# A change to a kernel

A Trainium2 kernel in raw Bass. Each change is traced through the code before it is run; then its result is given, and at the end why.

## The inputs

From the reference program:

~~~python
kernel_name = 'mk_audio_tower_d1_tok_audfeat512_r4_3da636'
_drawn_inputs = setup_inputs
def setup_inputs(seed: int=0):
    np.random.seed(seed)
    _w = jnp.asarray
    def _rec_inputs():
        import jax
        import jax.numpy as jnp
        _rk = jax.random.key(seed)
        x = -0.000392918 + 0.999932 * jax.random.normal(jax.random.fold_in(_rk, 1), (64, 125, 128), jnp.float32)
        return x
    x = _rec_inputs()
    def _L0_tok_setup():
        import jax, jax.numpy as jnp
        import numpy as np
        from jax import lax
        B, T, D = (32, 256, 128)
        UNITS, WINDOW = (128, 3)
        key = jax.random.key(seed)
        k1, k2 = jax.random.split(key)
        x = jax.random.normal(k1, (B, T, D), dtype=jnp.float32)
        kernel = jax.random.normal(k2, (WINDOW, D, UNITS * 3), dtype=jnp.float32) * 0.05
        return {'x': x, 'kernel': kernel}
    _L0_tok_all = _L0_tok_setup()
    _L0_tok_in = {k: v for k, v in _L0_tok_all.items() if k in ('kernel',)}
    del _L0_tok_all
    def _L0_attn_setup():
        import jax, jax.numpy as jnp
        import numpy as np
        BATCH, SEQ, CH, ORDER = (4, 2048, 128, 64)
        def _rtf_kernel(A, B, L):
            C = A.shape[0]
            a = jnp.concatenate([jnp.ones((C, 1), A.dtype), A], axis=-1)
            a_f = jnp.fft.rfft(a, n=L, axis=-1)
            b_f = jnp.fft.rfft(B, n=L, axis=-1)
            return jnp.fft.irfft(b_f / a_f, n=L, axis=-1)
        key = jax.random.key(seed)
        k1, k2, k3 = jax.random.split(key, 3)
        x = jax.random.normal(k1, (BATCH, SEQ, CH), dtype=jnp.float32)
        A = 0.01 * jax.random.normal(k2, (CH, ORDER), dtype=jnp.float32)
        B = 0.01 * jax.random.normal(k3, (CH, ORDER), dtype=jnp.float32)
        h0 = jnp.zeros((1,), dtype=jnp.float32)
        return {'x': x, 'A': A, 'B': B, 'h0': h0}
    _L0_attn_all = _L0_attn_setup()
    _L0_attn_in = {k: v for k, v in _L0_attn_all.items() if k in ('A', 'B', 'h0')}
    del _L0_attn_all
    def _L0_ffn_setup():
        import jax, jax.numpy as jnp
        import numpy as np
        TOP_K = 2
        key = jax.random.key(seed)
        k1, k2, k3, k4 = jax.random.split(key, 4)
        B, S, D, F, E = (4, 128, 128, 512, 16)
        hidden_states = jax.random.normal(k1, (B, S, D), dtype=jnp.float32)
        gate_weight = jax.random.normal(k2, (E, D), dtype=jnp.float32) * 0.02
        w1 = jax.random.normal(k3, (E, F, D), dtype=jnp.float32) * 0.02
        w2 = jax.random.normal(k4, (E, D, F), dtype=jnp.float32) * 0.02
        return {'hidden_states': hidden_states, 'gate_weight': gate_weight, 'w1': w1, 'w2': w2}
    _L0_ffn_all = _L0_ffn_setup()
    _L0_ffn_in = {k: v for k, v in _L0_ffn_all.items() if k in ('gate_weight', 'w1', 'w2')}
    del _L0_ffn_all
    return {'x': x, 'L0_tok_kernel': _L0_tok_in['kernel'], 'L0_attn_A': _L0_attn_in['A'], 'L0_attn_B': _L0_attn_in['B'], 'L0_attn_h0': _L0_attn_in['h0'], 'L0_ffn_gate_weight': _L0_ffn_in['gate_weight'], 'L0_ffn_w1': _L0_ffn_in['w1'], 'L0_ffn_w2': _L0_ffn_in['w2']}
def setup_inputs(seed=0):
    import zlib
    import numpy as np
    out = dict(_drawn_inputs(seed))
    spreads = {}
    factors = {'L0_attn_A': 5.213}
    for name, (base, spread) in spreads.items():
        noise = np.random.default_rng([zlib.crc32(name.encode()), seed]).standard_normal(out[name].shape)
        drawn = base * np.exp(spread * noise) if base else spread * noise
        out[name] = jnp.asarray(drawn.astype(out[name].dtype))
    for name, factor in factors.items():
        out[name] = (out[name] * factor).astype(out[name].dtype)
    return out
~~~

## The kernel

This version passes the check below. Parts that the changes do not touch are left out, as marked.

~~~python
from contextlib import ExitStack
import numpy as np
import concourse.bass as bass
from concourse import mybir
FP32 = mybir.dt.float32
FP32R = mybir.dt.float32r
BF16 = mybir.dt.bfloat16
I32 = mybir.dt.int32
ALU = mybir.AluOpType
ACT = mybir.ActivationFunctionType
AX = mybir.AxisListType
B, TIN, D = 64, 125, 128
WIN = 3
T = TIN - WIN + 1
ORDER = 64
NF = T // 2 + 1
E, FF = 16, 512
EPS = 1e-5
CB = 4
NCH = B // CB
CW = CB * T
XW = CB * TIN
NV = XW - WIN + 1
XBUF = 4
CG = 8
NCG = D // CG
HP = 8
NHP = D // HP
HRES = 12
HLAG = 4
KROW = 256
WARM = 112
HB = 8
NHB = B // HB
QB = 16
NQ = B // QB
QW = QB * E
NORM_POOL = 8
NCHUNK = 2 * NQ
SLOT = 128
NTOK = B * T
NT = (2 * NTOK + E * (SLOT - 1)) // SLOT
UNROLL = 12
GG = 3
GSLOTS = 4
GBUF = GG * GSLOTS
# ... lines 47 to 53 stand in the diff
OG = 4
ON_ACT = 16
PER_Q = ON_ACT // OG
BITS = 8
assert NT % GG == 0 and UNROLL % GBUF == 0 and NT <= 256 and NA <= UNROLLED
def groups():
    last = NT - GG
    return [(n, GG) for n in range(0, last, GG)] + [(n, 1) for n in range(last, NT)]
GROUPS = groups()
EARLY_GROUPS = UNROLLED // GG
SPLIT = 112
EXPO = 32
BIAS = 2.0 ** 23
BIAS_HI = 0x4B000000 >> 7
TROW = 128
NEG = -3.0e38
ARENA = 10128
def match_table():
    s = np.arange(128)
    rows = [(2.0 * (s >> i & 1) - 1) / 2 ** i for i in range(7)]
    rows.append(sum(1.0 - (s >> i & 1) for i in range(7)) / 2 ** 24)
    t = np.zeros((128, OG, 128))
    for r in range(128):
        t[r, r // BITS % OG] = rows[r % BITS]
    return t.reshape(128, OG * 128)
def tables():
    n = np.arange(ORDER, dtype=np.float64)[:, None]
    k = np.arange(NF, dtype=np.float64)[None, :]
    w = 2 * np.pi * k / T
    m = np.arange(T, dtype=np.float64)[None, :]
    half = np.where(np.arange(NF) == 0, 1.0, 2.0)[:, None] / T
    ph = 2 * np.pi * k.T * (T - 1 - m) / T
    out = {
        "dft": np.concatenate([np.cos(w * n), -np.sin(w * n), np.cos(w * (n + 1)), -np.sin(w * (n + 1))], 1),
        "idft": np.concatenate([half * np.cos(ph), -half * np.sin(ph)], 1),
        "route": np.concatenate([
            np.tile(E - np.arange(E)[None, :], (128, 1)),
            (np.arange(128)[:, None] % E == np.arange(E)[None, :]) * 1.0,
            1 + np.arange(128)[:, None] / 128.0,
            2.0 ** (8 * np.arange(NCHUNK)[None, :] + np.arange(128)[:, None] // E - EXPO),
            np.arange(128)[:, None]], 1),
        "match": match_table(),
    }
    return {k: v.astype(np.float32) for k, v in out.items()}
def build(nc, x, wconv, fa, fb, h0, gate, w1, w2, dft, idft, route, match, out, kpad, table):
# ... lines 99 to 105 left out
    with ctx:
# ... lines 107 to 240 left out
        P = [pb(f"P{n}") for n in range(8)]
        PG, PX, PH, PR, PW = P[0:3], P[3], (P[4], P[5]), P[5:7], P[7]
        PK = (P[4], P[7], P[7], P[7])
        PT = P[4]
        PRT = P[5]
        XP = (P[0], P[1], P[2], P[3], P[6], P[7])
        total_at, base_at, count_at, eid_at = P[2][:, 400:401], P[2][:, 402:403], P[2][:, 384:384 + E], P[2][0:1, 408:408 + NB]
        W1_AT, MATCH_AT = {}, {}
        at_ring = 2 * NHB
        for part, q in ((range(0, 4), 0), (range(4, 7), 1), (range(7, E), 2), ((), 3)):
            for m in part:
                W1_AT[m], at_ring = at_ring, at_ring + 1
# ... lines 253 to 312 left out
        xn2_pool = sem("xn2_pool")
        logits_mm = sem("logits_mm")
        route_step = sem("route_step")
        mask_ready = sem("mask_ready")
        diff_ready = sem("diff_ready")
        wgt_ready = sem("wgt_ready")
        onehot = sem("onehot")
        bits_ready = sem("bits_ready")
        ring_read = sem("ring_read")
        ring_mm = sem("ring_mm")
        bits_mm = sem("bits_mm")
        bitsT_ready = sem("bitsT_ready")
        match_ok = sem("match_ok")
        esum_zero = sem("esum_zero")
        code_mm = sem("code_mm")
        idx_ready = sem("idx_ready")
        ends_ready = sem("ends_ready")
        eid_mm = sem("eid_mm")
        eid_ready = sem("eid_ready")
        gathered = [sem(f"gathered{n}") for n in range(EARLY_GROUPS)]
        g_transposed = sem("g_transposed")
        GT_ready = sem("GT_ready")
        expert_mm = sem("expert_mm")
        silu_done = sem("silu_done")
        esum_step = sem("esum_step")
        hsum_mm = sem("hsum_mm")
        y_step = sem("y_step")
        R_ready = sem("R_ready")
        RT_mm = sem("RT_mm")
        RT_high = sem("RT_high")
        mix_mm = sem("mix_mm")
        mixed = sem("mixed")
        RT_low = sem("RT_low")
        sum_high = sem("sum_high")
        sum_low = sem("sum_low")
        y_transposed = sem("y_transposed")
        yh_ready = sem("yh_ready")
        yl_ready = sem("yl_ready")
        xr = x.rearrange("(n b) t d -> n t b d", b=CB)
        w1r = w1.rearrange("e (q p) d -> p e q d", p=128)
        FILT_LAST = 12
        W1_FIRST = 12
# ... lines 355 to 361 stand in the diff
            return bass.AP(kpad.tensor, q * HP * KROW, [[1, 128], [KROW, HP], [1, T]])
        block = ctx.enter_context(nc.Block())
        @block.sync
        def _(sp):
            def load_x(c):
                for lo, hi in ((0, SPLIT), (SPLIT, TIN)):
                    sp.dma_start(xin[lo:hi, c % XBUF], xr[c, lo:hi]).then_inc(x_in[c % XBUF], 16)
            wr = wconv.rearrange("w d n -> d w n")
            def load_wk(g):
                sp.dma_start(wk[:, :, g * D:(g + 1) * D], wr[:, :, g * D:(g + 1) * D]).then_inc(wk_in[g], 16)
            load_x(0)
            load_wk(0)
            load_wk(1)
            load_x(1)
            load_wk(2)
            sp.dma_start(ab[:, 0], fa).then_inc(ab_in, 16)
            sp.dma_start(ab[:, 1], fb).then_inc(ab_in, 16)
            sp.dma_start(dft_sb[:], dft).then_inc(ab_in, 16)
            sp.dma_start(idft_sb[:], idft).then_inc(ab_in, 16)
            sp.dma_start(h0c[:], bass.AP(h0.tensor, 0, [[0, 128], [1, 1]])).then_inc(ab_in, 16)
            sp.dma_start(gate_in[:], gate).then_inc(ab_in, 16)
            for n in range(2, XBUF):
                load_x(n)
            sp.dma_start(route_sb[:], route).then_inc(const_in, 16)
            sp.dma_start(match_in[:], match).then_inc(const_in, 16)
            sp.wait_ge(pool_const, 1)
            sp.dma_start(table[0:TROW, :], zero[:, 0:D]).then_inc(zero_out, 16)
            sp.dma_start(bass.AP(table.tensor, (TROW + T) * D, [[TROW * D, B], [1, (TROW - T) * D]]),
                         zero[0:B, 0:(TROW - T) * D]).then_inc(zero_out, 16)
            def load_piece(q):
                if q >= 2:
                    sp.wait_ge(hank_ready, q - 1)
                sp.dma_start(stage[:, q % 2], hankel(q)).then_inc(stage_in[q % 2], 16)
            for c in range(2, NCH):
                if c + 2 < NCH:
                    sp.wait_ge(x_transposed, c + 3 - XBUF)
                    load_x(c + 2)
                if c == HLAG:
                    sp.wait_ge(kpad_out, 16)
                if c >= HLAG:
                    load_piece(c - HLAG)
            for q in range(NCH - HLAG, NHP):
# ... lines 404 to 416 left out
            def clear(m, lo, hi):
                sp.wait_ge(ring_mm, W1_AT[m] + 1)
# ... lines 419 to 429 left out
            sp.wait_ge(g_transposed, EARLY_GROUPS)
# ... lines 431 to 438 left out
        def _(pool):
# ... lines 440 to 460 left out
            with pool.Fori(0, NCH // 2) as i:
                for k in range(2):
                    rstd(i * 2 + k, k)
            pool.wait_ge(ident_ok, 1)
            nc.gpsimd.tensor_scalar(cmat[:], ident[:], 1.0 / D, None, ALU.subtract).then_inc(pool_const, 1)
            same8 = same_in.unsqueeze(1).to_broadcast([128, 8, E])
            pool.wait_ge(const_in, 32)
            nc.gpsimd.tensor_scalar(matchb[:], match_in[:], 1.0, None, ALU.mult).then_inc(match_ok, 1)
            nc.gpsimd.tensor_scalar(identb[:], ident[:], BIAS, None, ALU.mult)
            nc.gpsimd.tensor_tensor(samef[:].rearrange("p (b e) -> p b e", b=8), same8,
                                    onef[:].rearrange("p (b e) -> p b e", b=8), ALU.mult)
            nc.gpsimd.tensor_tensor(befb[:].rearrange("p (b e) -> p b e", b=8), same8,
                                    trib[:].rearrange("p (b e) -> p b e", b=8), ALU.mult)
            pool.affine_select(out=befe[:].rearrange("p (b e) -> p b e", b=8),
                               in_=onef[:].rearrange("p (b e) -> p b e", b=8), compare_op=ALU.is_gt, fill=0.0,
                               base=0, pattern=[[0, 8], [1, E]], channel_multiplier=-1)
            pool.memset(biasb[:], BIAS)
            pool.memset(below[:], -6.0)
            nc.gpsimd.tensor_scalar(rankb[:], rank_in, 1.0, None, ALU.mult).then_inc(pool_const, 1)
            def norms(g):
                pool.wait_ge(ve2_ready, g + 1)
                qb = slice(g * QB, (g + 1) * QB)
                nc.gpsimd.tensor_tensor(rs2[0:T, qb], ve2[0:T, qb], mhalf[0:T], ALU.pow).then_inc(rstd2, 1)
                pool.wait_ge(rstd2, g + 1)
                for b in range((g + 1) * QB - NORM_POOL, (g + 1) * QB):
                    a = nc.gpsimd.tensor_scalar(XN[0:T, b], H[0:T, b], mm2[0:T, 0, b:b + 1],
                                                rs2[0:T, b:b + 1], ALU.subtract, ALU.mult)
                a.then_inc(xn2_pool, 1)
            norms(0)
            for i in range(7):
                pool.memset(powers[:, i:i + 1], 2 ** i)
            pool.memset(powers[:, 7:8], 2 ** 24).then_inc(pool_const, 1)
            norms(1)
            norms(2)
            norms(3)
            def gather(n, g):
                pool.indirect_dma_start(
                    out=row_of(n), out_offset=None, in_=table[0:(QA * QB + 1) * TROW, :] if n < NA else table[:, :],
                    in_offset=bass.IndirectOffsetOnAxis(ap=idx[:, n:n + 1], axis=0),
                ).then_inc(gathered[g if g < EARLY_GROUPS else (g - EARLY_GROUPS) % GSLOTS], 16)
            pool.wait_ge(idx_ready, 1)
            pool.wait_ge(table_out[0], 2 * QA * 16)
            pool.wait_ge(zero_out, 32)
            for g, (first, count) in enumerate(GROUPS):
                if g >= EARLY_GROUPS + GSLOTS:
                    pool.wait_ge(g_transposed, g - GSLOTS + 1)
                for n in range(first, first + count):
                    if n == QA * QB:
                        pool.wait_ge(table_out[1], 2 * (NQ - QA) * 16)
                    if n == NA:
                        pool.wait_ge(idx_ready, 2)
                    gather(n, g)
            pool.wait_ge(esum_step, NT)
            for i, e in enumerate(in_parts):
                pool.wait_ge(sum_high, i + 1)
                if i >= 2:
                    pool.wait_ge(hsum_mm, in_parts[i - 2] + 1)
                nc.gpsimd.tensor_tensor(suml[:, i % 2], esum[:, e * FF:(e + 1) * FF], sumh[:, i % 2].bitcast(FP32),
                                        ALU.subtract).then_inc(sum_low, 1)
        @block.tensor
        def _(pe):
            def x_transposes(c, k, nth):
                pe.wait_ge(x_in[k], 32 * (nth + 1))
                if not (isinstance(c, int) and c == 0):
                    pe.wait_ge(xl_ready, c)
                for q in range(CB):
                    mm = nc.tensor.transpose(PX[:, q * TIN:(q + 1) * TIN], xin[0:TIN, k, q], ident[0:TIN, 0:TIN])
                mm.then_inc(x_transposed, 1)
            def gate_products(g, k, wpart, xpart, place):
                for w in range(WIN):
                    mm = nc.tensor.matmul(PG[g][:, 0:NV], wpart[:, w, g * D:(g + 1) * D], xpart[:, k, w:w + NV],
                                          start=(place == 0 and w == 0), stop=(place == 2 and w == WIN - 1))
                return mm
            def gates(c, k):
                pe.wait_ge(xl_ready, c + 1)
                for g in range(3):
                    if g == 2 and isinstance(c, int) and c == NCH - 1:
                        h_transposes(c - 1, (c - 1) % 2, False)
                    pe.wait_ge(gate_act, 3 * c - 3 + g + 1)
                    for place, (wpart, xpart) in enumerate(((wh, xh), (wh, xl), (wl, xh))):
                        mm = gate_products(g, k, wpart, xpart, place)
                    mm.then_inc(gate_mm, 1)
            def keep_warm(bank, n):
                for _ in range(n):
                    nc.tensor.matmul(bank[:, 0:128], onef[:], onef[:], start=True, stop=True)
            def h_transposes(c, k, first):
                pe.wait_ge(h_ready, c + 1)
                if not first:
                    pe.wait_ge(H_ready, c - 1)
                for q in range(CB):
                    mm = nc.tensor.transpose(PH[k][0:T, q * D:(q + 1) * D], hT[:, k, q * T:(q + 1) * T], ident[:])
                mm.then_inc(h_transposed, 1)
            def w1_transposes(m):
                e = (m + E // 2) % E
                pe.wait_ge(w1_in[m // (E // 2)], 16)
                pe.wait_ge(ring_read, W1_AT[m] - 1)
                for q in range(4):
                    mm = nc.tensor.transpose(PR[W1_AT[m] % 2][:, q * 128:(q + 1) * 128], w1raw[:, e, q], ident[:])
                mm.then_inc(ring_mm, 1)
            def logits(n):
                pe.wait_ge(ring_read, n + 1)
                bank, at = P[n // 4], (n % 4) * 64
# ... lines 563 to 566 left out
            def x2_transposes(n):
                if n >= 2:
                    pe.wait_ge(ring_read, n - 1)
# ... lines 570 to 581 left out
            def ranks(q):
# ... lines 583 to 585 left out
                for h in range(2):
                    mm = nc.tensor.matmul(P[q][:, h:h + 1], mask[0:T, q, h * 128:(h + 1) * 128], oneb[0:T, 0:1],
# ... lines 588 to 605 left out
                base = P[q][:, 4:6]
# ... lines 607 to 609 left out
                nc.tensor.matmul(P[q][:, 5:6], samef[:], cntP[:, 2 * q:2 * q + 1], start=False, stop=False)
                nc.tensor.matmul(base, befb[:], cntP[:, 2 * q:2 * q + 2], start=False, stop=True).then_inc(base_mm, 1)
            def picks(q):
                pe.wait_ge(OHc_ready, q + 1)
                for n in range(2 * QB):
                    if n >= ON_ACT:
                        pe.wait_ge(onehot, q * ((2 * QB - ON_ACT) // OB) + (n - ON_ACT) // OB + 1)
                    else:
                        pe.wait_ge(ring_read, MATCH_AT[q, n // OG] + 1)
                    b, k = n // 2, n % 2
                    nc.tensor.matmul(P[q][:, QW + b * E:QW + (b + 1) * E], ohl[q % 2][0:T, n],
# ... lines 621 to 627 left out
            def matches(q):
                pe.wait_ge(bitsT_ready, q + 1)
                for a in range(PER_Q):
                    at = MATCH_AT[q, a]
                    pe.wait_ge(ring_read, at - 1)
# ... lines 633 to 635 left out
            def pick_transposes(q):
                pe.wait_ge(V_ready, q + 1)
                for h in range(2):
                    mm = nc.tensor.transpose(P[q][:, h * 128:(h + 1) * 128], Vs[:, h * 128:(h + 1) * 128], ident[:])
# ... lines 640 to 702 left out
                    c = g * CG + j
                    n = WARM if j < CG - 1 else B
                    mm = nc.tensor.matmul(PG[g % 3][0:T, j * B:j * B + n], hank[0:T, c // HP % HRES, c % HP],
                                          XF[0:T, c * B:c * B + n], start=True, stop=True)
                mm.then_inc(conv_mm, 1)
            pe.wait_ge(H_added, NCG)
            pe.wait_ge(gateT_ready, 1)
            pe.wait_ge(pool_const, 4)
            def totals(nth, chunks):
                for c in range(chunks):
                    mm = nc.tensor.matmul(total_at, samef[:], cntP[:, c:c + 1], start=(c == 0), stop=(c == chunks - 1))
                mm.then_inc(total_mm, 1)
            def tile_base(nth):
                pe.wait_ge(tiles_ready, nth)
                nc.tensor.matmul(base_at, befe[:], tilesb[:, nth - 1:nth], start=True, stop=True).then_inc(tile_base_mm, 1)
            def tile_experts(nth, n):
                pe.wait_ge(ends_ready, nth)
                nc.tensor.matmul(eid_at[:, 0:n], onef[0:E - 1, 0:1], ends[:, 0:n], start=True, stop=True).then_inc(eid_mm, 1)
            def codes(nth, bank, HBs, chunks, before):
                pe.wait_ge(eid_ready, nth)
                for c in range(chunks):
                    pe.wait_ge(VT_ready, c + 1)
                    for k, part in enumerate((VTa, VTb)):
                        pe.wait_ge(HB_ready, before + 2 * c + k + 1)
                        mm = nc.tensor.matmul(bank[:, 0:HBs.shape[-1]], part[:, c], HBs[:, k, c],
                                              start=(c == 0 and k == 0), stop=(c == chunks - 1 and k == 1))
                mm.then_inc(code_mm, 1)
            def g_transposes(g, landed, sources):
                pe.wait_ge(landed[0], landed[1])
                if not (isinstance(g, int) and g < 1):
                    pe.wait_ge(GT_ready, g)
                for j, src in enumerate(sources):
                    mm = nc.tensor.transpose(PT[:, j * SLOT:(j + 1) * SLOT], src, ident[:])
                mm.then_inc(g_transposed, 1)
            def transposes_of(g):
                if g >= len(GROUPS):
                    return
                first, count = GROUPS[g]
                slot = g if g < EARLY_GROUPS else (g - EARLY_GROUPS) % GSLOTS
                users = [i for i in range(g + 1) if i == slot or (i >= EARLY_GROUPS and (i - EARLY_GROUPS) % GSLOTS == slot)]
                g_transposes(g, (gathered[slot], 16 * sum(GROUPS[i][1] for i in users)),
                             [row_of(n) for n in range(first, first + count)])
# ... lines 745 to 758 stand in the diff
                if n % UNROLL == 0:
                    last = min(n + UNROLL, NT)
                    pe.load(regs[0:last - n], eid[0:1, n:last])
                g = next(i for i, (first, count) in enumerate(GROUPS) if first <= n < first + count)
                pe.wait_ge(GT_ready, g + 1)
                j = n - GROUPS[g][0]
                expert(n, expert_bank(n), GTs[:, g % 2, j * SLOT:(j + 1) * SLOT], n % UNROLL)
            for q in range(3):
                quarter_logits(q)
            ranks(0)
            quarter_logits(3)
            ranks(1)
            totals(1, 2 * QA)
            for m in range(0, 4):
                w1_transposes(m)
            pe.wait_ge(match_ok, 1)
            bit_transposes(0)
            matches(0)
            tile_base(1)
            for m in range(4, 7):
                w1_transposes(m)
            picks(0)
            pick_transposes(0)
            bit_transposes(1)
            matches(1)
            tile_experts(1, NA)
            picks(1)
            pick_transposes(1)
            for m in range(7, 10):
                w1_transposes(m)
            codes(1, P[4], HBA, 2 * QA, 0)
# ... lines 790 to 810 stand in the diff
            for c in range(NCHUNK):
# ... lines 812 to 830 stand in the diff
                if n in RT_AT:
                    pe.wait_ge(R_ready, 1)
                    h = RT_AT.index(n)
                    if h == 0:
                        pe.wait_ge(ring_read, MATCH_AT[NQ - 1, PER_Q - 1] + 1)
                    else:
                        pe.wait_ge(RT_low, h)
                    for k in range(4):
                        b = (4 * h + k) * HB
                        mm = nc.tensor.transpose(PRT[:, k * T:(k + 1) * T],
                                                 L[0:T, b:b + HB].rearrange("p b e -> p (b e)"), ident[0:T, 0:T])
                    mm.then_inc(RT_mm, 1)
            with pe.Fori(UNROLLED // UNROLL, NT // UNROLL) as i:
                pe.load(regs, eid[0:1, bass.ds(i * UNROLL, UNROLL)])
                for j in range(UNROLL // GG):
                    g = i * (UNROLL // GG) + j
                    slot = (j + 1) % GSLOTS
                    nth = i - UNROLLED // UNROLL + (j + 1) // GSLOTS
                    g_transposes(g + 1, (gathered[slot], 16 * GG * (nth + 2)), rows[slot * GG:(slot + 1) * GG])
                    pe.wait_ge(GT_ready, g + 1)
                    for k in range(GG):
                        expert(i * UNROLL + j * GG + k, XP[(j * GG + k) % len(XP)],
                               GTs[:, j % 2, k * SLOT:(k + 1) * SLOT], j * GG + k)
            for n in range(NT // UNROLL * UNROLL, NT):
                g = next(i for i, (first, count) in enumerate(GROUPS) if first <= n < first + count)
                if n == GROUPS[g][0]:
                    transposes_of(g + 1)
                expert_of(n)
            pe.wait_ge(esum_step, NT)
            for e in range(E):
                if e >= 4:
                    pe.wait_ge(y_step, e - 3)
                if e not in in_parts:
                    nc.tensor.matmul(P[e % 4][:, :], onef[:], esum[:, e * FF:(e + 1) * FF],
                                     start=True, stop=True).then_inc(hsum_mm, 1)
                else:
                    k = in_parts.index(e) % 2
                    pe.wait_ge(sum_low, in_parts.index(e) + 1)
                    nc.tensor.matmul(P[e % 4][:, :], oner[:], sumh[:, k], start=True, stop=False)
                    nc.tensor.matmul(P[e % 4][:, :], oner[:], suml[:, k], start=False, stop=True).then_inc(hsum_mm, 1)
            pe.wait_ge(y_step, E + 1)
            for n in range(2):
                mm = nc.tensor.transpose(P[4 + n][:, 0:128], yrep.rearrange("p b e -> p (b e)"), ident[:])
            mm.then_inc(y_transposed, 1)
            keep_warm(P[6], 5)
            pe.wait_ge(RT_low, 2)
            for n in range(2 * NHB):
# ... lines 878 to 882 left out
                for place, (rpart, ypart) in enumerate(((RTh, yh), (RTl, yh), (RTh, yl))):
                    if n < 2 and place == 2:
                        pe.wait_ge(yl_ready, n + 1)
                    mm = nc.tensor.matmul(P[n % 4][0:T, :], rpart[:, n // 8, n // 2 % 4],
# ... lines 887 to 890 left out
        def _(act):
            def gate_acts(c, k, first):
                for g, (dst, func) in enumerate(((zg, ACT.Tanh), (fg, ACT.Sigmoid), (og, ACT.Sigmoid))):
                    if g == 2 and isinstance(c, int) and c == NCH - 1:
# ... lines 895 to 905 left out
            def copy_H(c, k):
                act.wait_ge(h_transposed, c + 1)
                nc.scalar.copy(H[0:T, bass.ds(c * CB, CB)].rearrange("p b c -> p (b c)") if not isinstance(c, int)
                               else H[0:T, c * CB:(c + 1) * CB].rearrange("p b c -> p (b c)"),
                               PH[k][0:T, :]).then_inc(H_ready, 1)
            def copy_w1T(m):
                e = (m + E // 2) % E
                act.wait_ge(ring_mm, W1_AT[m] + 1)
# ... lines 914 to 916 left out
                nc.scalar.copy(w1T[:, e * FF:(e + 1) * FF], PR[W1_AT[m] % 2][:, :]).then_inc(ring_read, 1)
            def filters(q, k, nth):
                act.wait_ge(stage_in[k], 16 * (nth + 1))
                if isinstance(q, int):
# ... lines 921 to 975 left out
            def copy_x2T(n):
# ... lines 977 to 979 left out
                nc.scalar.copy(x2T[:, n % 2].rearrange("p b t -> p (b t)"), PR[n % 2][:, 0:4 * T]).then_inc(ring_read, 1)
            def code_OH(q):
                act.wait_ge(mask_ready, q + 1)
                if q == 0:
                    act.wait_ge(const_in, 32)
                if q >= 2:
                    act.wait_ge(pick_mm, 2 * QB * (q - 1))
                nc.scalar.mul(OHc[0:T, q % 2], OH[0:T, q].rearrange("p k b e -> p (k b e)"),
                              code_t[0:T]).then_inc(OHc_ready, 1)
            def copy_V(q):
# ... lines 990 to 992 left out
                nc.scalar.copy(Vs[:], P[q][:, QW:2 * QW]).then_inc(V_ready, 1)
# ... lines 994 to 998 left out
            def low_onehots(q):
                for a in range(PER_Q):
                    act.wait_ge(ring_mm, MATCH_AT[q, a] + 1)
                    if q >= 2:
                        act.wait_ge(pick_mm, 2 * QB * (q - 2) + (a + 1) * OG)
                    nc.scalar.activation(ohl[q % 2][0:T, a * OG:(a + 1) * OG].rearrange("p n s -> p (n s)"),
                                         PR[MATCH_AT[q, a] % 2][0:T, :], ACT.Relu,
                                         bias=below[0:T]).then_inc(ring_read, 1)
            mine = [b for b in range(B) if b % QB < QB - NORM_POOL]
            per = len(mine) // NQ
            for n in range(7):
                copy_x2T(n)
            for n in range(7, 12):
                for b in mine[2 * (n - 7):2 * (n - 6)]:
                    if b < QB:
                        norm2(b)
                copy_x2T(n)
            for n in range(12, 16):
                if n == 14:
                    code_OH(0)
                for b in mine[per + 2 * (n - 12):per + 2 * (n - 11)]:
                    norm2(b)
                copy_x2T(n)
            code_OH(1)
            for m in range(0, 4):
                copy_w1T(m)
            copy_bits(0)
            low_onehots(0)
            for m in range(4, 7):
                copy_w1T(m)
            copy_V(0)
            copy_bits(1)
            low_onehots(1)
            copy_V(1)
            for m in range(7, E):
                copy_w1T(m)
            def copy_GT(g, bank, done, count=GG):
                act.wait_ge(g_transposed, g + 1)
                if done is not None:
                    act.wait_ge(expert_mm, done)
                nc.scalar.copy(GTs[:, bank, 0:count * SLOT], PT[:, 0:count * SLOT]).then_inc(GT_ready, 1)
            def copy_of(g):
                if g < len(GROUPS):
                    copy_GT(g, g % 2, sum(GROUPS[g - 2]) if g >= 2 else None, GROUPS[g][1])
            def silu(n, bank):
                act.wait_ge(expert_mm, n + 1)
# ... lines 1045 to 1083 stand in the diff
                if n in RT_AT:
                    h = RT_AT.index(n)
                    act.wait_ge(RT_mm, h + 1)
                    nc.scalar.copy(xh[:, h, 0:4 * T], PRT[:, 0:4 * T]).then_inc(RT_high, 1)
            with act.Fori(UNROLLED // UNROLL, NT // UNROLL) as i:
                for j in range(UNROLL // GG):
                    g = i * (UNROLL // GG) + j
                    copy_GT(g + 1, (j + 1) % 2, i * UNROLL + j * GG)
                    for k in range(GG):
                        silu(i * UNROLL + j * GG + k, XP[(j * GG + k) % len(XP)])
            for n in range(NT // UNROLL * UNROLL, NT):
                g = next(i for i, (first, count) in enumerate(GROUPS) if first <= n < first + count)
                if n == GROUPS[g][0]:
                    copy_of(g + 1)
                silu_of(n)
            nc.scalar.copy(oner[:], onef[:])
            act.wait_ge(esum_step, NT)
            for i, e in enumerate(in_parts):
                if i >= 2:
                    act.wait_ge(hsum_mm, in_parts[i - 2] + 1)
                nc.scalar.copy(sumh[:, i % 2], esum[:, e * FF:(e + 1) * FF]).then_inc(sum_high, 1)
            act.wait_ge(y_transposed, 1)
            for b in range(HB):
                nc.scalar.mul(yh[:, b], P[4][:, 0:128], bmask[:, b:b + 1]).then_inc(yh_ready, 1)
        @block.vector
        def _(dve):
            v = nc.vector
            def moments(st, m, ve, done, count, ready):
                v.tensor_tensor(m[:, 1], st[:, :, 1], st[:, :, 4], ALU.subtract)
                v.tensor_tensor(m[:, 2], st[:, :, 2], st[:, :, 5], ALU.add)
                v.tensor_tensor(m[:, 0], st[:, :, 1], st[:, :, 4], ALU.add).then_inc(done, 1)
                dve.wait_ge(done, count + 1)
                v.scalar_tensor_tensor(out=m[:, 1], in0=m[:, 1], scalar=0.25, in1=m[:, 1],
                                       op0=ALU.mult, op1=ALU.mult)
                v.tensor_scalar(m[:, 2], m[:, 2], 1.0 / D, EPS, ALU.mult, ALU.add).then_inc(done, 1)
                dve.wait_ge(done, count + 2)
                v.tensor_scalar(m[:, 0], m[:, 0], 0.5, None, ALU.mult).then_inc(done, 1)
                v.tensor_tensor(ve, m[:, 1], m[:, 2], ALU.add).then_inc(ready, 1)
            def cell(c, k):
                dve.wait_ge(gate_act, 3 * c + 3)
                v.scalar_tensor_tensor(out=cc[:, k], in0=fg[:, k], scalar=-1.0, in1=zg[:, k],
                                       op0=ALU.add, op1=ALU.mult).then_inc(cell_step, 1)
# ... lines 1126 to 1130 left out
                if not (isinstance(c, int) and c < 2):
                    dve.wait_ge(h_transposed, c - 1)
                v.tensor_tensor(hT[:, k], cc[:, k], og[:, k], ALU.mult).then_inc(h_ready, 1)
            def H_of(c, q):
                at = c * CB + q
                return H[0:T, at] if isinstance(at, int) else H[0:T, bass.ds(at, 1)].rearrange("p a c -> p (a c)")
# ... lines 1137 to 1143 left out
            def norm(c, k):
                dve.wait_ge(rstd1, c + 1)
                for q in range(CB):
                    at = c * CB + q
                    dst = XC[0:T, :, at] if isinstance(at, int) else XC[0:T, :, bass.ds(at, 1)].rearrange("p c a -> p (c a)")
# ... lines 1149 to 1259 left out
            def top2(q, between):
# ... lines 1261 to 1269 left out
                given = P[q][0:T, 0:QW].rearrange("p (b e) -> p b e", b=QB)
# ... lines 1271 to 1285 left out
            def counts(q):
                dve.wait_ge(count_mm, q + 1)
                v.tensor_copy(cntP[:, 2 * q:2 * q + 2], P[q][:, 0:2]).then_inc(count_ready, 1)
            def places(q):
# ... lines 1290 to 1295 left out
                bits = P[q][:, 4:6].bitcast(I32)
# ... lines 1297 to 1318 left out
            def placed(q):
                dve.wait_ge(VT_mm, q + 1)
                for h in range(2):
                    c = 2 * q + h
                    src = P[q][:, h * 128:(h + 1) * 128]
# ... lines 1324 to 1390 left out
            regs = [dve.alloc_register(f"dve_expert{k}") for k in range(UNROLL)]
            def accumulate(n, bank, reg):
                e = dve.snap(regs[reg], min_val=0, max_val=E - 1)
                dve.wait_ge(silu_done, n + 1)
                if not (isinstance(n, int) and n == 0):
                    dve.wait_ge(esum_step, n)
                at = esum[:, bass.ds(e * FF, FF)]
                v.tensor_tensor(at, at, bank[:, :], ALU.add).then_inc(esum_step, 1)
            def add_tile(n):
                if n == 0:
                    dve.wait_ge(esum_zero, 64)
                if n % UNROLL == 0:
                    last = min(n + UNROLL, NT)
                    dve.load(regs[0:last - n], eid[0:1, n:last])
                accumulate(n, expert_bank(n), n % UNROLL)
            top2(1, more_stats(3))
            for b in range(3 * QB + (4 * 11 + 2) // 3, 4 * QB):
                bn(b)
            counts(1)
            moments2(3)
            places(0)
            tile_counts(1)
            low_onehots(0, 0)
            low_onehots(0, 1)
            first_list()
            shift(2)
            places(1)
            places_in_list(2 * QA, ALU.is_ge)
            low_onehots(1, 0)
            low_onehots(1, 1)
            for c in range(2 * QA):
                tile_onehots(HBA, c)
            dve.wait_ge(ends_ready, 1)
            experts_of_tiles(1, 0, NA)
            placed(0)
            placed(1)
            index_list(1, P[4], 0, NA)
            shift(3)
            top2(2, nothing)
            counts(2)
            def between(i):
                if i == 5:
# ... lines 1433 to 1445 stand in the diff
            dve.wait_ge(total_mm, 2)
# ... lines 1447 to 1470 stand in the diff
            by_quarter = [a[0:T].rearrange("p (q b) e -> p q b e", q=NQ) for a in (L, Ltmp)]
            for k, dst in enumerate(by_quarter):
                w = wgt[0:T, 1 + k].rearrange("p (q b) -> p q b", q=NQ).unsqueeze(3).to_broadcast([T, NQ, QB, E])
                step(v.tensor_tensor(dst, OH[0:T, :, k], w, ALU.mult))
                add_tile(16 + k)
            v.tensor_tensor(L[0:T], L[0:T], Ltmp[0:T], ALU.add).then_inc(R_ready, 1)
            for n in range(18, UNROLLED):
                add_tile(n)
                if n in RT_AT:
                    h = RT_AT.index(n)
                    dve.wait_ge(RT_high, h + 1)
                    v.tensor_tensor(xl[:, h, 0:4 * T], PRT[:, 0:4 * T], xh[:, h, 0:4 * T].bitcast(FP32),
                                    ALU.subtract).then_inc(RT_low, 1)
            with dve.Fori(UNROLLED // UNROLL, NT // UNROLL) as i:
                dve.load(regs, eid[0:1, bass.ds(i * UNROLL, UNROLL)])
                for k in range(UNROLL):
                    accumulate(i * UNROLL + k, XP[k % len(XP)], k)
            for n in range(NT // UNROLL * UNROLL, NT):
                add_tile(n)
            dve.wait_ge(w2_in, 16)
            for e in range(E):
                dve.wait_ge(hsum_mm, e + 1)
                if e >= 2:
                    dve.wait_ge(y_step, e - 1)
                v.tensor_tensor_reduce(out=junk[e % 2], in0=w2_sb[:, e], in1=P[e % 4][:, :], scale=1.0, scalar=0.0,
                                       op0=ALU.mult, op1=ALU.add, accum_out=y[:, e:e + 1]).then_inc(y_step, 1)
            dve.wait_ge(y_step, E)
            v.tensor_tensor(yrep[:], y.unsqueeze(1).to_broadcast([128, HB, E]),
                            small[:, 1].unsqueeze(1).to_broadcast([128, HB, E]), ALU.mult).then_inc(y_step, 1)
            dve.wait_ge(y_transposed, 1)
            for b in range(HB):
                dve.wait_ge(yh_ready, b + 1)
                a = v.scalar_tensor_tensor(out=yl[:, b], in0=P[5][:, 0:128], scalar=bmask[:, b:b + 1],
                                           in1=yh[:, b].bitcast(FP32), op0=ALU.mult, op1=ALU.subtract)
                if b % 4 == 3:
                    a.then_inc(yl_ready, 1)
            for n in range(2 * NHB):
                dve.wait_ge(mix_mm, n + 1)
                hv = H[0:T, 4 * n:4 * (n + 1)].rearrange("p b c -> p (b c)")
                v.tensor_tensor(hv, P[n % 4][0:T, :], hv, ALU.add).then_inc(mixed, 1)
_INS = ["x", "L0_tok_kernel", "L0_attn_A", "L0_attn_B", "L0_attn_h0", "L0_ffn_gate_weight", "L0_ffn_w1", "L0_ffn_w2"]
# ... lines 1512 to 1529 left out
~~~

## The check

Each version is built for the chip and then run in the instruction-level simulator with its race detector on. The run must end, and the outputs must be finite and agree with the reference within bounds. A version can fail by a data race, a semaphore race, a deadlock, NaN or inf, wrong values, a read of memory that it has not written, or a refusal by the build. The simulator fills memory that was never written with NaN and refuses most reads of bytes that still belong to an earlier tile. The race detector takes semaphore waits and drains, with what follows from them, as order. Queue order serves between TensorE's matmuls and transposes, except in the row-tile case below; on another engine it does not order a compute instruction's write after an earlier compute instruction's read, whatever the distance. It also counts as data races, when nothing orders them, two engines on one PSUM bank and 32-partition quadrant, reads included; two matmuls from different row tiles of one tiling mode into one bank and quadrant; and two Pool instructions in which different Q7 cores both read or both write the same 16 partitions, the cores being counted from each operand's start partition. A wait on an engine's compute instruction covers its earlier compute instructions. Most reads of SBUF or PSUM bytes last written under another tensor's name are refused, padding included.

## Change 1, to the kernel above

~~~diff
--- before.py
+++ after.py
@@ -47,7 +47,6 @@
 QA = 2
 NA = -(-(2 * QA * QB * T - E * (SLOT - 1)) // SLOT)
 NB = NT - NA
-NEARLY = 12
 UNROLLED = 4 * UNROLL
 OUT_OF_LIST = 999.0
 OB = 8
@@ -355,7 +354,7 @@
         RT_AT = (23, 26)
         in_parts = list(range(3, E, 2))
         def expert_bank(n):
-            return P[n % 2] if n < NEARLY else XP[(n - NEARLY) % len(XP)]
+            return XP[n % len(XP)]
         def row_of(n):
             return XN[:, n] if n < UNROLLED else rows[(n - UNROLLED) % GBUF]
         def hankel(q):
@@ -745,14 +744,12 @@
             regs = [pe.alloc_register(f"pe_expert{k}") for k in range(UNROLL)]
             def expert(n, bank, stat, reg):
                 e = pe.snap(regs[reg], min_val=0, max_val=E - 1)
-                if not isinstance(n, int) or n >= NEARLY + len(XP):
+                if not isinstance(n, int) or n >= len(XP):
                     pe.wait_ge(esum_step, n - 5)
-                elif n == NEARLY + 4:
+                elif n == 4:
                     pe.wait_ge(ring_read, MATCH_AT[NQ - 1, PER_Q - 1] + 1)
-                elif n == NEARLY + 5:
+                elif n == 5:
                     pe.wait_ge(idx_ready, 2)
-                elif 2 <= n < NEARLY + 2:
-                    pe.wait_ge(esum_step, n - 1)
                 nc.tensor.matmul(bank[:, :], stat, w1T[:, bass.ds(e * FF, FF)],
                                  start=True, stop=True).then_inc(expert_mm, 1)
             def expert_of(n):
@@ -790,21 +787,11 @@
             for m in range(10, E):
                 w1_transposes(m)
             ranks(2)
-            pe.wait_ge(ring_read, W1_AT[E - 1] + 1)
-            transposes_of(0)
-            transposes_of(1)
-            expert_of(0)
-            expert_of(1)
             bit_transposes(2)
             matches(2)
-            expert_of(2)
             picks(2)
             pick_transposes(2)
-            expert_of(3)
             ranks(3)
-            transposes_of(2)
-            expert_of(4)
-            expert_of(5)
             bit_transposes(3)
             matches(3)
             pe.wait_ge(VT_ready, 6)
@@ -812,19 +799,13 @@
                 nc.tensor.matmul(count_at, spread(c, 128), samef[:, 0:E], start=(c == 0), stop=(c == NCHUNK - 1))
             totals(2, NCHUNK)
             tile_base(2)
-            expert_of(6)
-            expert_of(7)
             picks(3)
             pick_transposes(3)
             tile_experts(2, NB)
-            transposes_of(3)
-            expert_of(8)
-            expert_of(9)
             codes(2, P[7], HBB, NCHUNK, 4 * QA)
-            expert_of(10)
-            transposes_of(4)
-            expert_of(11)
-            for n in range(NEARLY, UNROLLED):
+            pe.wait_ge(ring_read, W1_AT[E - 1] + 1)
+            transposes_of(0)
+            for n in range(UNROLLED):
                 if n % GG == 0:
                     transposes_of(n // GG + 1)
                 expert_of(n)
@@ -1045,39 +1026,23 @@
                 nc.scalar.activation(bank[:, :], bank[:, :], ACT.Silu).then_inc(silu_done, 1)
             def silu_of(n):
                 silu(n, expert_bank(n))
-            code_OH(2)
-            copy_of(0)
             for b in mine[2 * per:3 * per]:
                 norm2(b)
-            copy_of(1)
-            silu_of(0)
-            silu_of(1)
+            code_OH(2)
             copy_bits(2)
             low_onehots(2)
-            silu_of(2)
             copy_V(2)
-            silu_of(3)
             for b in mine[3 * per:4 * per]:
                 norm2(b)
             code_OH(3)
-            copy_of(2)
-            silu_of(4)
-            silu_of(5)
             copy_bits(3)
             low_onehots(3)
-            silu_of(6)
-            silu_of(7)
             copy_V(3)
-            copy_of(3)
-            silu_of(8)
-            silu_of(9)
-            silu_of(10)
-            copy_of(4)
-            silu_of(11)
             act.wait_ge(diff_ready, 2)
             nc.scalar.activation(wgt[0:T, 1], wgt[0:T, 0], ACT.Sigmoid)
             nc.scalar.activation(wgt[0:T, 2], wgt[0:T, 0], ACT.Sigmoid, scale=-1.0).then_inc(wgt_ready, 1)
-            for n in range(NEARLY, UNROLLED):
+            copy_of(0)
+            for n in range(UNROLLED):
                 if n % GG == 0:
                     copy_of(n // GG + 1)
                 silu_of(n)
@@ -1433,13 +1398,9 @@
                     places(2)
                 if i in (7, 9):
                     low_onehots(2, (i - 7) // 2)
-                if i in (8, 10):
-                    add_tile((i - 8) // 2)
             top2(3, between)
             counts(3)
             v.tensor_tensor(wgt[0:T, 0], mx[0:T, 0], mx[0:T, 1], ALU.subtract).then_inc(diff_ready, 1)
-            add_tile(2)
-            add_tile(3)
             places(3)
             placed(2)
             low_onehots(3, 0)
@@ -1447,24 +1408,18 @@
             step(v.tensor_scalar(small[:, 0], count_at, 1.0, None, ALU.max))
             tile_counts(2)
             low_onehots(3, 1)
-            add_tile(4)
             second_list()
             places_in_list(NCHUNK, ALU.is_lt)
-            add_tile(5)
             dve.wait_ge(code_mm, 1)
             for c in range(NCHUNK):
-                if c == 4:
-                    add_tile(6)
                 tile_onehots(HBB, c)
             experts_of_tiles(2, NA, NB)
-            add_tile(7)
             placed(3)
-            add_tile(8)
             index_list(2, P[7], NA, NB)
             dve.wait_ge(diff_ready, 1)
             v.tensor_tensor(wgt[0:T, 0], wgt[0:T, 0], rs2[0:T], ALU.mult).then_inc(diff_ready, 1)
             step(v.reciprocal(small[:, 1], small[:, 0]))
-            for n in range(9, 16):
+            for n in range(16):
                 add_tile(n)
             dve.wait_ge(wgt_ready, 1)
             dve.wait_ge(pick_mm, 2 * QB * NQ)
~~~

### Trace

**1. The hunks in order.**
- The constant `NEARLY = 12` goes.
- `expert_bank(n)` changes from `P[n % 2]` for n < 12 to `XP[n % len(XP)]` for all n. XP is P0, P1, P2, P3, P6, P7.
- The waits in `expert` are re-keyed: n = 4 on `ring_read`, n = 5 on `idx_ready`, n ≥ 6 on `esum_step`.
- TensorE: experts 0..11 and `transposes_of(0..4)` leave the routing code. The wait `ring_read >= W1_AT[E-1]+1`, `transposes_of(0)` and a loop over 0..47 follow `codes(2)`.
- ScalarE: copies and silus 0..11 move after the `wgt` sigmoids, and `norm2` of quarter 2 moves ahead of `code_OH(2)`.
- VectorE: `add_tile(0..8)` leave the routing code, and `range(16)` replaces `range(9, 16)`.

**2. Names and sizes.** No printed line still uses `NEARLY`. NT = (15744 + 2032)//128 = 138, NA = 46, NB = 92, UNROLLED = 48 and EARLY_GROUPS = 16. `eid_at` spans columns 408..499 of P2, inside its 512. No buffer grows.

**3. Is each bank free at its first expert?** Experts 0..3 write P0..P3 with no wait of their own, so earlier TensorE waits must cover every reader.
- P0 and P1: `copy_V` is covered by `V_ready` in `pick_transposes`. `placed(0)` and `placed(1)` are covered by `codes`, which executes `pe.wait_ge(VT_ready, c + 1)` up to 8.
- P2: `placed(2)` is covered by `VT_ready, 6`. The reads of `count_at`, `total_at` and `base_at` precede `experts_of_tiles(2, NA, NB)` on VectorE. Its `eid_at` read is announced by `eid_ready`, and `codes(2)` waits `eid_ready` 2.
- P3: `copy_V(3)` is covered by `V_ready` 4. `placed(3)` is the last `VT_ready`, 8, waited for c = 7.

All of these waits stand before expert 0 in TensorE's queue. Four banks close.

**4. P6 and P7.** Expert 4 takes P6, which is PR[1], and waits `ring_read >= MATCH_AT[3,3]+1`. That is the last ring read, the one by `low_onehots(3)`. Expert 5 takes P7, where `codes(2, P[7], ...)` writes and `index_list(2, P[7], NA, NB)` reads; it waits `idx_ready` 2. `copy_bits(3)`, which may read P7 through PK, is behind `bitsT_ready` 4, waited in `matches(3)`.

**5. Reuse.** Expert 6 returns to P0 and waits `esum_step` 1, which is add 0. Expert 20 uses P2, last used by tile 14, and waits 15, which is add 14. Expert 47 uses P7, last used by 41, and waits 42. The Fori begins at n = 48 with `XP[(j*GG+k) % 6]`. Since 48 % 6 = 0 the mapping continues. Before the change, (n−12) % 6 gave the same banks from n = 12 on. Outside the Fori no bank mismatch arises between TensorE, ScalarE and VectorE, because all three call `expert_bank` there.

**6. P4 and GTs.** `transposes_of(0)` writes PT = P4. The last reader there is `index_list(1, P[4], ...)`. The gathers start after `pool.wait_ge(idx_ready, 1)`, and `g_transposes` waits on `gathered`, so the read is finished. Then n = 0 issues group 1 after `GT_ready` 1, and n = 3 issues group 2 after `GT_ready` 2. On ScalarE, `copy_of(2)` at n = 3 waits `expert_mm` 3, and `silu_of(0..2)` come before it. At n = 45, group 16 is transposed from slot 0, where count = 16·(3+3) = 96. This agrees with the Fori's first `nth` arithmetic for the following slots.

**7. Do the queues lock?** VectorE now goes through all of routing without waiting for `silu_done`.
- `top2(2)` frees `ranks(2)`. `places(2)` inside `top2(3)` frees `bit_transposes(2)`, then ScalarE's `copy_bits(2)` and `low_onehots(2)`, then `picks(2)` and `copy_V(2)`.
- `ranks(3)` follows `top2(3)`, `counts(3)` and `places(3)` follow it, then matches.
- `placed(2)` gives `VT_ready` 6, then the totals, `tile_counts(2)`, `tile_base(2)`, and `low_onehots(3, 1)` for `picks(3)`.
- `second_list` and `experts_of_tiles(2)` feed `codes(2)`, and `index_list(2)` follows.

ScalarE meets `diff_ready` 2 before `copy_of(0)`. VectorE increments it before its first `add_tile`, so there is no cycle. `wgt_ready` is given before silu 0, and VectorE wants it after tile 15.

**8. Did the removed VectorE adds order something else?** `accumulate` waits `esum_step, n`, which covers work before add n−1. Could `places(3)` overwrite scratch still being read by `places(2)`? `ranks(3)` needs masks and counts from later VectorE work before it gives its base, so a wait on that base would cover this; the wait inside `places` is left out. Between `places_in_list(NCHUNK)` and the first `tile_onehots`, the old add 5 waited only for add 4, which stood before `second_list`, so it never ordered that pair. The first list runs the same helpers with no adds at all. `small` goes through `step`, and the in-place write of `wgt[0:T, 0]` follows `dve.wait_ge(diff_ready, 1)`. The bodies of the helpers are not shown.

**9. ScalarE's earlier `norm2(2)`.** `norm2` of quarter 2 no longer follows `mask_ready` 3. Could it read statistics too soon? Its body is left out. The same function is called for quarters 0 and 1 during `copy_x2T`, with no printed wait beside it. Pool's `norms(2)` writes the other rows of XN without `mask_ready`, so XN itself needs no such order. No deadlock follows: `shift(2)` and `shift(3)` precede `top2(2)` on VectorE and need nothing that comes after `norm2` on ScalarE.

**10. Weights and registers.** All of w1T is ready, since `ring_read >= W1_AT[E-1]+1` is kept before tile 0. The TensorE `eid` load at n = 36 reads columns 36..47, of which 46 and 47 are from the second list; `codes(2)` has waited `eid_ready` 2. VectorE's own load at n = 36 comes after `index_list(2)`, whose result depends on `codes(2)`. `esum_zero` 64 is still waited at n = 0.

**11. Gather targets.** `idx_ready` 2 now arrives before any expert. Gathers into `XN[:, 32..]` wait for `table_out[1]`, and groups 16..19 go into `rows`, behind `idx_ready` 2. The W1 transposes are earlier in TensorE's queue than `codes(2)`, and TensorE completes matmuls in order, so a raw weight region would be free. What `rows` overlays is not shown. Groups from 20 on keep the `g_transposed` wait.

**12. Weighing.** No printed line fails. The change gives up overlap between routing and experts, and keeps every bank behind a wait. The riskiest new access is expert 3's write of P3 with no wait of its own, closed by `pe.wait_ge(VT_ready, c + 1)` at c = 7. What remains open is the hidden bodies of `norm2` and the VectorE helpers, and the overlay of `rows`. The forecast is a pass.

Verdict before the run: it passes the check (chance of passing: 87 in 100).

### Result

The version failed with a semaphore race.

~~~text
SemaphoreRace: Pool (I-443) increments semaphore 185:gathered0 from 48 to 64 and is not ordered after PE (I-2271)'s wait for it >= 48, which can be met by Pool (I-297) (incremented it to 16), Pool (I-300) (incremented it to 32), Pool (I-303) (incremented it to 48) and also by Pool (I-300) (incremented it to 32), Pool (I-303) (incremented it to 48) and this update: on hardware the wait may pass after either.
~~~

## Trying a fix

The message concerns `gathered0`. TensorE's wait for at least 48 is the one in `transposes_of(0)`; Pool's three gathers of group 0 supply 48. Pool's increment from 48 to 64 is the first gather of group 16, which reuses that semaphore by `(g - EARLY_GROUPS) % GSLOTS`. Groups 16 to 19 reuse `gathered` 0 to 3 with no `g_transposed` wait. Formerly `idx_ready` 2, waited at n = NA = 46, ordered them: it needs `codes(2)`, and `transposes_of(0..3)` stood before that. Change 1 put `transposes_of(0)` and the expert loop after `codes(2)`, so that order is lost for all four slots. It is enough that Pool learns that the slot's earlier group was transposed. A wait in the gather loop supplies this and keeps experts out of routing; moving transposes back would undo the change.

~~~diff
--- before.py
+++ after.py
@@ -504,4 +504,6 @@
                 if g >= EARLY_GROUPS + GSLOTS:
                     pool.wait_ge(g_transposed, g - GSLOTS + 1)
+                elif g >= EARLY_GROUPS:
+                    pool.wait_ge(g_transposed, g - EARLY_GROUPS + 1)
                 for n in range(first, first + count):
                     if n == QA * QB:
~~~

Groups 16 to 19 now wait for `g_transposed` 1 to 4. Each of those transposes follows its own wait on `gathered` 0 to 3, so the reused increments come after it. Transposes 0 to 3 need only early gathers, already issued, and expert progress that asks nothing later of Pool, so no cycle appears. From group 20 the stronger wait remains. The left-out helper bodies could still hide another order that the removed interleaving supplied, but no printed line shows one. Chance of passing: 88 in 100.

The patched version passed the check.

The pass confirms that the reported race is gone and that no deadlock or second fault shows; the patched version was not run on a chip. The patch cures the fault and keeps the move. It gives up early issue: group 19's gathers now wait for `transposes_of(3)`, issued at n = 6. Separate semaphores for those groups would be another cure. That `idx_ready` 2 comes from `index_list(2, ...)` and "needs `codes(2)`" rests on left-out `index_list` lines.

## Why change 1 failed

For a wait for at least a count made up of DMA increments, as here, an uncounted increment is safe only when ordered after the wait or after the increments that the wait counted. The Trainium skill's DMA page agrees: two DMAs in flight on one semaphore can let a wait pass early. Before the change, `add_tile(8)`, printed ahead of `index_list(2, ...)`, gave that order: it waits for `silu_done` 9, which needs expert 8, and `transposes_of(0..3)` with their waits stood before expert 8 in TensorE's queue. On a chip a transpose could read an unlanded row; that is possible rather than certain, and not run.

The trace in hindsight. Step 11 missed the fault. Its clause "groups 16..19 go into `rows`, behind `idx_ready` 2" is true, but it looked only at the destination rows, without asking which semaphore those gathers raise or what that wait still implied. Its "`idx_ready` 2 now arrives before any expert" was true: expert 0 needs `copy_of(0)`, which stands behind `diff_ready` 2, and VectorE gives that after `index_list(2, ...)`.

Step 6 had even counted that group 16 shares slot 0, but checked only the consumer's total of 96. Step 8 asked what the removed adds ordered, yet only for VectorE's own data.

Step 12's "No printed line fails" was false for the same reason: the Pool loop and the index in `gather` are printed. Step 8's "waited only for add 4" omits the `silu_done` wait in `accumulate`.

To carry over. When work is moved past a signal such as `idx_ready`, list what that signal implied before, and check each reuse of a semaphore that DMAs raise: the next increment must be ordered after the earlier wait on it, or after the increments that this wait counted.
